# A change to a kernel

A Trainium2 kernel in raw Bass. Each change is traced through the code before it is run; then its result is given, and at the end why.

## The inputs

From the reference program:

~~~python
kernel_name = 'mk_prb_d2_jaxref_r4_2d0a06'
~~~

The reference program's inputs, by name, type and shape:

~~~text
L0_attn_seq_embeddings: float32 [8, 1024, 256]
L0_attn_in_proj_w: float32 [1024, 256]
L0_attn_conv_w: float32 [512, 1, 4]
L0_attn_conv_b: float32 [512]
L0_attn_x_proj_w: float32 [96, 512]
L0_attn_dt_proj_w: float32 [512, 64]
L0_attn_dt_proj_b: float32 [512]
L0_attn_A_log: float32 [512, 16]
L0_attn_D: float32 [512]
L0_attn_out_proj_w: float32 [256, 512]
L0_attn_ffn_w1: float32 [1024, 256]
L0_attn_ffn_b1: float32 [1024]
L0_attn_ffn_w2: float32 [256, 1024]
L0_attn_ffn_b2: float32 [256]
L0_ffn_scores: float32 [1024, 8]
L0_ffn_expert_weights: float32 [1024, 2]
L0_ffn_top_experts: int32 [1024, 2]
L0_ffn_w1: float32 [256, 2048]
L0_ffn_w2: float32 [2048, 256]
L1_attn_qkv_w: float32 [256, 768]
L1_attn_qkv_b: float32 [768]
L1_attn_w1_write: float32 [256, 64]
L1_attn_w2_write: float32 [256, 64]
L1_attn_w1_read: float32 [256, 64]
L1_attn_w2_read: float32 [256, 64]
L1_attn_memv_w: float32 [256, 256]
L1_attn_memv_b: float32 [256]
L1_attn_memg_w: float32 [256, 16]
L1_attn_memg_b: float32 [16]
L1_attn_mem_scale: float32 [16]
L1_attn_out_w: float32 [256, 256]
L1_attn_out_b: float32 [256]
L1_attn_J: float32 [6, 6]
L1_attn_decays: float32 [16]
L1_ffn_W1: float32 [1024, 256]
L1_ffn_b1: float32 [1024]
L1_ffn_W2: float32 [256, 1024]
L1_ffn_b2: float32 [256]
L1_ffn_scale: float32 []
~~~

## The kernel

This version passes the check below. Parts that the changes do not touch are left out, as marked.

~~~python
from contextlib import ExitStack
import concourse.bass as bass
from concourse import mybir
F32 = mybir.dt.float32
F32R = mybir.dt.float32r
BF16 = mybir.dt.bfloat16
ALU = mybir.AluOpType
ACT = mybir.ActivationFunctionType
AX_X = mybir.AxisListType.X
P = 128
B, S, D = 8, 1024, 256
NT = S // P
KD = D // P
HALF = 512
NC = S // HALF
TC = HALF // P
DI, NS, DTR, NCONV = 512, 16, 64, 4
MI = DI // P
FF = 1024
MF = FF // P
ME = 2048 // P
H, DH, NG = 16, 16, 8
VC = 2 * (DH + 1)
VW = 64
SLOTS = 3
VP = 32
VC1 = DH + 1
NPQ = 21
FCH = 3
FR = 7 * H
EPS = 1e-5
LN_UNITS = [("xt", c, k) for c in range(NC) for k in range(KD)]
WEIGHTS = [("in", KD * 2 * DI), ("xproj", MI * (DTR + 2 * NS)), ("dt", DI), ("oproj", MI * D), ("qk", KD * 2 * D), ("ta", KD * 464), ("tb", KD * 320), ("out", KD * D),
           ("g1", KD * FF), ("g2", MF * D), ("f1", KD * FF), ("f2", MF * D)]
PARAMS = [("convw", MI * NCONV), ("convb", MI), ("dtb", MI), ("alog", MI * NS), ("dskip", MI), ("fb1", MF),
# ... lines 36 to 38 left out
def columns(layout):
    at, out = 0, {}
    for name, n in layout:
        out[name] = (at, at + n)
        at += n
    return out, at
W_AT, W_ALL_COLS = columns(WEIGHTS)
W_COLS = W_AT["f1"][0]
P_AT, P_COLS = columns(PARAMS)
def ring_plan(units, orders=None):
    plan, owner, turn = {}, {}, {"a": {}, "v": {}}
    for name, _, drainers in units if orders is None else ():
# ... lines 51 to 54 left out
        for who, order in orders.items():
# ... lines 56 to 69 left out
def moe_pre0(i):
    if i in (1, 2, 3, 4):
        return [("xm", 0, i - 1)]
    if i in (5, 6, 7, 8):
        return [("cv", 0, i - 5)]
    if i in (9, 10, 11, 12):
        return [("res", 0, i - 9)]
    if i == ME + 2:
        return [("xd", 0)]
    if ME + 4 <= i < ME + 4 + MI:
        return [("dl", 0, i - ME - 4)]
    return []
def prelude_units():
    out = [("xt", 0, c, k) for c in range(NC) for k in range(KD)]
    for i in range(NC * ME):
        out += moe_pre0(i) + [("moe", i // ME, i % ME)]
    return out
NH = B * NC
ND = 2
MD = MI // ND
STEPS = ND * NS * MD
GROUPS = ND * NS
BC_SLOTS = 4
DRIVE_SLOTS = 3
DECAY_BANKS = (2, 3, 4, 5)
SIDE_BANKS = (6, 7)
MOE_BANKS = (2, 3, 4)
W_SLOTS = 4
POOL_STATES = (0, 4, 8, 12)
def step_of(j, e, n, d):
    return ((j * ND + e) * NS + n) * MD + d
def group_of(j, e, n):
    return (j * ND + e) * NS + n
def by_pool(n):
    return n in POOL_STATES
def pool_group(j, e, n):
    return (j * ND + e) * len(POOL_STATES) + POOL_STATES.index(n)
def weighs_to(k):
    pairs, n, d = k // (NS * MD), k // MD % NS, k % MD
    return (pairs * (NS - len(POOL_STATES)) + n - sum(m < n for m in POOL_STATES)) * MD + (0 if by_pool(n) else d)
def piece_of(j, e, u, d):
    n = u - sum(m + 1 < u for m in POOL_STATES)
    return ((j * ND + e) * (NS + 1 - len(POOL_STATES)) + n) * MD + d
# ... lines 113 to 145 left out
PASSES = {"xt": 0.55, "xm": 2, "cv": 4, "yt": 0.55, "res": 2, "m": 4, "xd": 4, "h": 2, "dl": 1, "o": 4.5,
          "mu": 0.2, "var": 0.2}
PER_STEP = 1.42
DRAINS = {"o": "v", "mu": "v", "var": "v"}
def side_times():
    at, out = 0.0, []
    for i in range(NH + 2):
        at = max(at, float(i * STEPS))
        for unit in side_units(i):
            long = PASSES[unit[0]] / PER_STEP
            edge = (int(at) // (NS * MD) + 1) * NS * MD
            if long > 1 and at + long > edge + 0.5:
                at = edge + 1.0
            out.append((unit, at, at + long))
            at += long
    return out
def put(table, at, task, end=NH * STEPS):
    table.setdefault(min(int(at), end), []).append(task)
SIDE = side_times()
PE_AT, ACT_AT, DVE_AT, POOL_AT, SP_AT = {}, {}, {}, {}, {}
put(SP_AT, NH * GROUPS, ("again", B - 1), NH * GROUPS)
for _unit, _from, _to in SIDE:
    _kind, _j = _unit[0], _unit[1]
# ... lines 169 to 193 left out
    if _kind == "res" and _unit[2] == TC - 1:
        put(ACT_AT, _to + 7, ("silu_g", _j))
    if _kind == "xd":
        put(SP_AT, (_to + 6) / 2 + 3, ("rows", _j), NH * GROUPS)
    if _kind == "dl" and _unit[2] == MI - 1:
        put(ACT_AT, _to + 6, ("soft", _j))
        for _e in range(ND):
            put(POOL_AT, (_to + 7 + 4 * _e) / 2 + 3, ("du", _j, _e), NH * GROUPS)
    if _kind == "h" and _unit[2] == MF - 1:
        put(ACT_AT, _to + 6, ("gelu", _j))
put(SP_AT, 8, ("fetch", 1), NH * GROUPS)
put(SP_AT, (2 * STEPS + 6) / 2 + 3, ("fetch", 2), NH * GROUPS)
put(SP_AT, ((NH - 1) * STEPS + 6) / 2 + 3, ("again", B - 2), NH * GROUPS)
for _b in range(1, B):
    for _t in range(NT):
        put(DVE_AT, (_b * NC - 2) * STEPS + 36 + _t, ("stats", _b, _t))
        put(ACT_AT, (_b * NC - 2) * STEPS + 56 + _t, ("norm", _b, _t))
# ... lines 211 to 215 left out
def layer0_units():
    side = turn = 0
    out = []
    for unit in prelude_units() + [u for u, _, _ in SIDE]:
        if unit[0] == "moe":
            out.append((unit, [MOE_BANKS[turn % len(MOE_BANKS)]], "a"))
            turn += 1
        else:
            out.append((unit, [SIDE_BANKS[side % len(SIDE_BANKS)]], DRAINS.get(unit[0], "a")))
            side += 1
    return out
def max_chunks():
    return [(it, ch) for it in range(NT) for ch in range(it // TC + 1)]
def exp_chunks():
    return [(jt, ch) for ch in range(NC) for jt in range(TC * (ch + 1))]
def max_width(it, ch):
    return min(HALF, (it + 1) * P - ch * HALF)
def exp_width(jt, ch):
    return min(HALF, (ch + 1) * HALF - jt * P)
UNITS = len(exp_chunks())
ROW = NG * UNITS
PAIRS = B * NG
RING_COLS = 4 * S + HALF
EXPS = [(g, jt, ch) for g in range(PAIRS) for jt, ch in exp_chunks()]
def exps_plan():
    plan, at = [], 0
    for _, jt, ch in EXPS:
        width = 2 * exp_width(jt, ch)
        if at + width > RING_COLS:
            at = 0
        need = max([n // 2 + 1 for n, (a, w, _) in enumerate(plan) if n >= len(plan) - 24 and a < at + width
                    and at < a + w], default=0)
        plan.append((at, width, need))
        at += width
    return plan
EXPS_AT = exps_plan()
EXP_AT = {e: n for n, e in enumerate(EXPS)}
def last_exp(g):
    return ("st", g, NT - 1, NC - 1)
WIDE_BANKS = ([4, 5], [6, 7])
DENSE_BANKS = ([0], [1], [3])
PV_BANK = 2
SCORES = {P: 0.26, 2 * P: 0.32, 3 * P: 0.37, HALF: 0.43}
LENGTH = {"xt": 0.55, "qk": 1.8, "pa": 1.6, "pb": 1.35, "lt": 0.5, "jw": 0.6, "fw": 0.5, "fr": 0.5, "ms": 2.2,
          "zt": 0.55, "wo": 1.8, "e1": 0.35, "e2": 0.7, "f1": 1.85, "o": 3.55}
EMPTY_A = {"xt": 0.61, "qk": 0.69, "pa": 0.55, "pb": 0.24, "lt": 0.6, "jw": 0.49, "zt": 0.6, "f1": 0.69, "mt": 0.27}
EMPTY_V = {"qk": 0.75, "pa": 0.6, "pb": 0.43, "fw": 1.42, "fr": 0.75, "ms": 0.22, "e1": 0.75, "e2": 0.75, "o": 0.42,
           "wo": 0.68, "mt": 0.28, "ot": 1.1}
LEAD = 20
LAG = 4
SPANS = {"early": (-40, -26), "late": (-28, 4), "second": (12, 20), "mlp": (10, 80), "close": (8, 16)}
def layer1_tasks():
    tasks, before, place = {}, {}, {}
    def add(engine, unit, length, tick, *after, late=0.06):
        kind = (engine, unit[0])
        tasks[(engine,) + unit] = (length, tick, [a for a in after + (before.get(kind),) if a], late)
        before[kind] = (engine,) + unit
    def spread(units, first, span):
        total, at = sum(LENGTH[u[0]] for u in units), 0.0
        for u in units:
            place[u] = first + span[0] + (span[1] - span[0]) * at / total
            at += LENGTH[u[0]]
    def dense(unit, *after, a=(), v=()):
        kind = unit[0]
        add("p", unit, LENGTH[kind], place[unit], *after)
        if kind in EMPTY_A:
            add("a", unit, EMPTY_A[kind], place[unit], ("p",) + unit, *a)
        if kind in EMPTY_V:
            add("v", unit, EMPTY_V[kind], place[unit], (("a" if kind == "qk" else "p"),) + unit, *v)
    def tiles(*kind):
        return [kind + (c, k) for c in range(NC) for k in range(KD)]
    def project(n):
        for i in range(2):
            for c in range(NC):
                a = [("s", "stack", g) for g in range(max(0, 4 * n - SLOTS), 4 * n)] if i + c == 0 else []
                dense(("qk", n, i, c), ("a", "xt", n // 2, c, KD - 1), a=a)
        for g in range(4 * n, 4 * n + 4):
            add("s", ("stack", g), 8.8, g * UNITS - LEAD - 8, ("v", "qk", n, 1, NC - 1),
                ("p",) + last_exp(g - SLOTS) if g >= SLOTS else None, late=2.6)
# ... lines 295 to 414 left out
    for name, (_, _, after, _) in tasks.items():
# ... lines 416 to 420 left out
    free, orders, banks, held = {e: 0.0 for e in "pavgs"}, {e: [] for e in "pavgs"}, {}, {}
    for _ in tasks:
# ... lines 423 to 431 left out
        start, _, name = best
        length, _, _, late = tasks[name]
# ... lines 434 to 441 left out
        elif e in "av" and unit in held:
# ... lines 443 to 453 left out
PE_ORDER, ACT_ORDER, DVE_ORDER, POOL_ORDER, SP_ORDER = [L1_ORDERS[e] for e in "pavgs"]
def layer1_units():
    out = []
    for unit in PE_ORDER:
        if unit in L1_BANKS:
            out.append((unit, L1_BANKS[unit], "".join(who for who, order in (("a", ACT_SET), ("v", DVE_SET)) if unit in order)))
    return out
ACT_SET, DVE_SET = set(ACT_ORDER), set(DVE_ORDER)
L0_PLAN = ring_plan(layer0_units())
L1_PLAN = ring_plan(layer1_units(), {"a": ACT_ORDER, "v": DVE_ORDER})
def build(nc, x_in, w_in, p_in, moe1_in, moe2_in, resid, out):
    ctx = ExitStack()
    with ctx:
        def sb(name, shape, dt=F32, where=ctx):
            return where.enter_context(nc.sbuf_tensor(name, shape, dt))
        def sem(name):
            return ctx.enter_context(nc.semaphore(name))
        p_all = sb("p_all", [P, P_COLS])
        arena_at = -(-nc.sbuf_base // 32) * 32
        arena_end = nc.sbuf_usable_end // 32 * 32
        sb("arena", [P, (arena_end - arena_at) // 4])
        def place(at, *buffers):
            views = []
            for name, shape, *dt in buffers:
                views.append(nc.alloc_sbuf_tensor_at(name, shape, dt[0] if dt else F32, offset=at))
                n = 4
                for extent in shape[1:]:
                    n *= extent
                at += -(-n // 32) * 32
            assert at <= arena_end, (at, arena_end)
            return views + [at]
        def param(name):
            a, b = P_AT[name]
            return p_all[:, a:b]
        ident = param("ident")
        L0_COLS = W_AT["qk"][0]
        bc_wide, drive, heavy, held, after_scan = place(
            arena_at, ("bc_wide", [P, BC_SLOTS, 2, HALF]), ("drive", [P, DRIVE_SLOTS, MD, HALF]),
            ("heavy", [P, W_SLOTS, HALF]), ("held", [P, MD, HALF]))
        (w_l0, w_mlp0, taps, neg_a, ew_sum, ln_stats, ln_mv, ln_rstd, ln_shift, row_stats, row_mv, row_q, carry, tail,
         x_row0, mix, xT0, raw_at) = place(
            after_scan, ("w_l0", [P, L0_COLS]), ("w_mlp0", [P, W_ALL_COLS - W_COLS]), ("taps", [P, MI, NCONV, P]),
            ("neg_a", [P, MI * NS]), ("ew_sum", [P, NT]), ("ln_stats", [P, NT, 6]), ("ln_mv", [P, NT, 2]),
            ("ln_rstd", [P, NT]), ("ln_shift", [P, NT]), ("row_stats", [P, NT, 6]), ("row_mv", [P, 2]),
            ("row_q", [P, 8]), ("carry", [P, ND, NS, MD]), ("tail", [P, MI, NCONV - 1]),
            ("x_row0", [P, NT, D]), ("mix", [P, NT, D]), ("xT0", [P, KD, S]))
        raw, xd_rows, mT, xm0, delta0, du0, gate0, gate1, par1_at = place(
            raw_at, ("raw", [P, MI, NCONV - 1 + HALF]), ("xd_rows", [DTR + 2 * NS, HALF]), ("mT", [P, KD, HALF]),
            ("xm0", [P, MI, HALF]), ("delta0", [P, MI, HALF]), ("du0", [P, MI, HALF]), ("gate0", [P, TC, DI]),
            ("gate1", [P, TC, DI]))
        xm1, delta1, du1, h0, _ = place(
            par1_at, ("xm1", [P, MI, HALF]), ("delta1", [P, MI, HALF]), ("du1", [P, MI, HALF]), ("h0", [P, MF, HALF]))
        yT, _ = place(raw_at, ("yT", [P, MI, HALF]))
        moe2, moe_h, _ = place(par1_at, ("moe2", [P, ME, D]), ("moe_h", [P, 3, HALF]))
        moe1, _ = place(par1_at + 3 * MI * HALF * 4, ("moe1", [P, KD, ME * P]))
        xm, delta, du, gate = (xm0, xm1), (delta0, delta1), (du0, du1), (gate0, gate1)
        w_up0 = w_mlp0[:, 0:KD * FF].rearrange("p (k n) -> p k n", k=KD)
        w_down0 = w_mlp0[:, KD * FF:].rearrange("p (k n) -> p k n", k=MF)
        bc_dram = nc.dram_tensor("bc_dram", (NH, NS, 2, HALF), F32, kind="Internal").ap()
        (w_l1, x_row, xn1, xT, ident_b, mask_b, ln1_stats, ln1_mv, ln1_rstd, l1_at) = place(
            arena_at, ("w_l1", [P, W_COLS - L0_COLS]), ("x_row", [P, NT, D]), ("xn1", [P, NT, D]),
            ("xT", [P, 2, KD, S + 1]), ("ident_b", [P, P], BF16), ("mask_b", [P, P], BF16),
            ("ln1_stats", [P, NT, 6]), ("ln1_mv", [P, NT, 2]), ("ln1_rstd", [P, NT]))
        assert arena_at + 4 * (W_COLS - L0_COLS) <= after_scan
        def weight(name, k=None):
            a, b = W_AT[name]
            v = w_l0[:, a:b] if b <= L0_COLS else w_l1[:, a - L0_COLS:b - L0_COLS]
            return v if k is None else v.rearrange("p (k n) -> p k n", k=k)
# ... lines 522 to 535 left out
        linesT, jlines, _ = place(lines_at, ("linesT", [6 * H, HALF]), ("jlines", [P, TC, H, 6]))
        square, _ = place(lines_at, ("square", [P, TC, 2 * H, 6]))
        prod = xn1[0:FR, 0:FCH * HALF // D, :].rearrange("p a d -> p (a d)").rearrange("p (c n) -> p c n", c=FCH)
        g1, g2, h_at = place(body_at, ("g1", [P, KD, FF]), ("g2", [P, MF, D]))
        h1, _ = place(h_at, ("h1", [P, MF, HALF]))
        zT, _ = place(h_at, ("zT", [P, KD, S]))
        ps = ctx.enter_context(nc.psum_tensor("ps", [P, 8, 512], F32))
        def acc_tile(tt):
            return ps[:, tt // 2, (tt % 2) * D:(tt % 2 + 1) * D]
        def state_bank(k):
            return ps[:, DECAY_BANKS[k % len(DECAY_BANKS)], :]
        def of_pair(tile, e):
            return tile[:, e * MD * P:(e + 1) * MD * P]
# ... lines 549 to 551 left out
        weights1_in = sem("weights1_in")
# ... lines 553 to 566 left out
        tail_done = sem("tail_done")
        raw_done = sem("raw_done")
        xm_silu = sem("xm_silu")
        gate_silu = sem("gate_silu")
        softplus_done = sem("softplus_done")
        bc_saved = sem("bc_saved")
        bc_in = [sem(f"bc_in{i}") for i in range(BC_SLOTS)]
        du_done = sem("du_done")
        skip_done = sem("skip_done")
        decay_done = sem("decay_done")
        driven = sem("driven")
        scanned = sem("scanned")
        weighed = sem("weighed")
        carried = sem("carried")
        piece_added = sem("piece_added")
        held_weighed = sem("held_weighed")
        held_carried = sem("held_carried")
        held_added = sem("held_added")
# ... lines 585 to 645 left out
        def claim(plan, unit):
            banks, _, need, _ = plan[unit]
            if need["a"]:
                nc.tensor.wait_ge(drained_a, need["a"])
            if need["v"]:
                nc.tensor.wait_ge(drained_v, need["v"])
            return ps[:, banks[0]:banks[-1] + 1, :].rearrange("p b n -> p (b n)")
        def full(eng, plan, unit):
            banks, ready, _, _ = plan[unit]
            eng.wait_ge(ring_filled, ready)
            return ps[:, banks[0]:banks[-1] + 1, :].rearrange("p b n -> p (b n)")
        def drained(eng, plan, unit, who):
            eng.wait_ge(drained_a if who == "a" else drained_v, plan[unit][3][who])
        chain = {"v": 0, "a": 0, "p": 0}
        def link(who, ins):
            chain[who] += 1
            signal = {"v": chain_v, "a": chain_a, "p": chain_p}[who]
            ins.then_inc(signal, 1)
            {"v": nc.vector, "a": nc.scalar, "p": nc.gpsimd}[who].wait_ge(signal, chain[who])
        def end_round(eng, n, leader=False):
            chain.update(v=0, a=0, p=0)
            eng.sem_inc(round_done, 1)
            if leader:
                eng.wait_ge(round_done, 5)
                for one in per_round + [round_done]:
                    eng.sem_clear(one)
                eng.sem_inc(round_go, 1)
            else:
                eng.wait_ge(round_go, n)
                eng.sem_inc(round_seen, 1)
        def loads(n, clears):
            use = n // SLOTS
            return 96 * (use + 1) + (32 * use if clears else 0)
        def wide(ap, middle):
            return ap.unsqueeze(1).broadcast_to([ap.shape[0], middle, ap.shape[1]])
        def tokens(t, n=P, shift=1):
            return slice(shift + t * P, shift + t * P + n)
        def products(eng, dst, c6):
            by_q = dst[:, :, :].rearrange("p t (q h) -> p t q h", h=H)
            at = 0
            for p in range(6):
                n = 6 - p
                last = eng.tensor_tensor(by_q[:, :, at:at + n, :],
                                         c6[:, :, :, p].unsqueeze(2).broadcast_to([P, TC, n, H]),
                                         c6[:, :, :, p:6].rearrange("p t h q -> p t q h"), ALU.mult)
                at += n
            return last
        block = ctx.enter_context(nc.Block())
        @block.sync
        def _(sp):
# ... lines 696 to 702 left out
            def keep_rows(j):
                drained(sp, L0_PLAN, ("xd", j), "a")
                sp.dma_start(bc_dram[j].rearrange("n w t -> w n t"), xd_rows[DTR:, :]).then_inc(bc_saved, 16)
            keep_rows(0)
            sp.wait_ge(acc_read, 2 * NC)
            sp.dma_start(resid[0].rearrange("(t p) d -> p t d", p=P), mix[:, :, :]).then_inc(x0_stored, 16)
            def row_task(task):
                kind, b = task[0], task[1]
                if kind == "rows":
                    keep_rows(b)
                elif kind == "again":
                    drained(sp, L0_PLAN, ("xt", min(b + 2, B - 1), NC - 1, KD - 1), "a")
                    if b == 0:
                        sp.wait_ge(x0_stored, 16)
                    else:
                        sp.wait_ge(joined, TC * b)
                    source = resid[0] if b == 0 else x_in[b]
                    sp.dma_start(x_row0[:, :, :], source.rearrange("(t p) d -> p t d", p=P)).then_inc(x_again, 16)
                elif kind == "keep":
                    sp.wait_ge(joined, TC * (b + 1))
                    sp.dma_start(resid[b + 1].rearrange("(t p) d -> p t d", p=P), mix[:, :, :]).then_inc(x_kept, 16)
                elif kind == "fetch":
                    drained(sp, L0_PLAN, ("xt", b - 1, NC - 1, KD - 1), "a")
                    if b >= 3:
                        sp.wait_ge(joined, TC * (b - 2))
                    sp.dma_start(x_row0[:, :, :], x_in[b].rearrange("(t p) d -> p t d", p=P)).then_inc(x_fetched, 16)
            for g in range(NH * GROUPS):
                for task in SP_AT.get(g, ()):
                    row_task(task)
                j, n = g // GROUPS, g % NS
                if g >= BC_SLOTS:
                    old = g - BC_SLOTS
                    sp.wait_ge(driven, old + 1)
                    if by_pool(old % NS):
                        sp.wait_ge(held_weighed, pool_group(old // GROUPS, old // NS % ND, old % NS) + 1)
                    else:
                        sp.wait_ge(weighed, weighs_to(MD * (old + 1)))
                sp.wait_ge(bc_saved, 16 * (j + 1))
                sp.dma_start(bc_wide[:, g % BC_SLOTS, :, :], bc_dram[j, n:n + 1].broadcast_to([P, 2, HALF]))\
                  .then_inc(bc_in[g % BC_SLOTS], 16)
            sp.wait_ge(piece_added, piece_of(NH, 0, 0, 0))
            sp.dma_start(w_l1[:, :], w_in[:, L0_COLS:W_COLS]).then_inc(weights1_in, 16)
            for task in SP_AT[NH * GROUPS]:
                row_task(task)
            sp.wait_ge(x_kept, 16 * B)
            end_round(sp, 1, leader=True)
            plan = L1_PLAN
            sp.wait_ge(setup1_p, 1)
            for task in SP_ORDER:
# ... lines 752 to 769 left out
                elif kind == "stack":
# ... lines 771 to 774 left out
                    if n >= SLOTS:
                        full(sp, plan, last_exp(n - SLOTS))
                        for row in (48, 112):
                            sp.dma_start(qs[row:row + 2, slot, :].bitcast(F32).rearrange("p (i d) -> p i d", d=D),
                                         zero_rows.bitcast(F32).unsqueeze(1).broadcast_to([2, S // D, D]))\
                              .then_inc(q_in[slot], 16)
                    for half in range(2):
                        for hi, lo, dst, signal, order in ((q_hi, q_lo, qs, q_in, "hhl"), (k_hi, k_lo, ks, k_in, "hlh")):
                            j = 2 * (n % 4) + half
                            for r, part in enumerate(order):
                                src = hi if part == "h" else lo
                                row = 64 * half + DH * r
                                sp.dma_start(dst[row:row + DH, slot, :].bitcast(F32),
                                             src[DH * j:DH * (j + 1), :].bitcast(F32)).then_inc(signal[slot], 16)
                elif kind == "maxima":
                    for who in "av":
# ... lines 791 to 806 left out
        def _(pe):
            mm, tp = nc.tensor.matmul, nc.tensor.transpose
            def mlp_down(plan, unit, tag_hidden, down, first, last_one):
                drained(pe, plan, unit, "a")
                for tt in range(TC):
                    last = mm(acc_tile(tt), tag_hidden[:, tt * P:(tt + 1) * P], down, start=(first and tt % 2 == 0),
                              stop=last_one, skip_group_check=True)
                last.then_inc(h_read, 1)
# ... lines 815 to 910 left out
            def add_y(j, e, u, d):
                slot = piece_of(j, e, u, d) % W_SLOTS
                for t in range(TC):
                    last = mm(acc_tile(t)[:, d * P:(d + 1) * P], heavy[:, slot, t * P:(t + 1) * P], ident,
                              is_transpose=True, start=(u == 0 and d == 0 and t % 2 == 0), stop=(u == NS),
                              skip_group_check=True)
                last.then_inc(piece_added, 1)
            def add_held(j, e, n):
                pe.wait_ge(held_weighed, pool_group(j, e, n) + 1)
                for d in range(MD):
                    for t in range(TC):
                        last = mm(acc_tile(t)[:, d * P:(d + 1) * P], held[:, d, t * P:(t + 1) * P], ident,
                                  is_transpose=True, start=False, stop=False, skip_group_check=True)
                last.then_inc(held_added, 1)
            for k in range(NH * STEPS):
                j, e, n, d = k // STEPS, k // (NS * MD) % ND, k // MD % NS, k % MD
                for unit in PE_AT.get(k, ()):
                    side(unit)
                if n == 0 and d == 0:
                    if k:
                        pe.wait_ge(y_gated, TC * (j * ND + e))
                    for i in range(MD):
                        pe.wait_ge(skip_done, (j * ND + e) * MD + i + 1)
                        add_y(j, e, 0, i)
                if not by_pool(n):
                    pe.wait_ge(weighed, weighs_to(k) + 1)
                    add_y(j, e, n + 1, d)
                if d == MD - 1 and n >= 2 and by_pool(n - 2):
                    add_held(j, e, n - 2)
            for unit in PE_AT[NH * STEPS]:
                side(unit)
            end_round(pe, 1)
            pe.wait_ge(weights1_in, 16)
            pe.wait_ge(setup1_a, 2)
            pe.wait_ge(setup1_v, 3)
            pe.wait_ge(setup1_p, 1)
            plan = L1_PLAN
            def attend(e):
                kind, g = e[0], e[1]
                slot, use, b = g % SLOTS, g // SLOTS, g // NG
                if kind == "sm":
                    it, ch = e[2], e[3]
                    both = claim(plan, e)
                    if it == 0:
                        pe.wait_ge(q_in[slot], loads(g, True))
                        pe.wait_ge(k_in[slot], loads(g, False))
                    n, diagonal = max_width(it, ch), it // TC == ch
                    for i in range(2):
# ... lines 959 to 972 left out
                elif kind == "st":
                    jt, ch = e[2], e[3]
                    both = claim(plan, e)
                    if jt == 0 and ch == 0:
                        pe.wait_ge(neg_in[slot], 32 * (use + 1))
                    n = exp_width(jt, ch)
                    at = (ch + 1) * HALF - n
# ... lines 980 to 1108 left out
            def f(out_, in_, func, **kw):
                return nc.scalar.activation(out_, in_, func, **kw)
# ... lines 1111 to 1118 left out
            def norm_tile(b, t):
                act.wait_ge(scale_done, b + 1)
                act.wait_ge(offset_done, b + 1)
                f(x_row0[:, t, :], x_row0[:, t, :], ACT.Identity, scale=ln_rstd[:, t:t + 1],
                  bias=ln_shift[:, t:t + 1]).then_inc(norm_done, 1)
# ... lines 1124 to 1313 left out
        def _(dve):
            V = nc.vector
# ... lines 1316 to 1401 left out
            def weigh(k):
                j, e, n, d = k // STEPS, k // (NS * MD) % ND, k // MD % NS, k % MD
                g, piece = k // MD, piece_of(j, e, n + 1, d)
                dve.wait_ge(scanned, k + 1)
                if d == 0 and piece + 1 >= W_SLOTS:
                    dve.wait_ge(piece_added, piece - W_SLOTS + 2)
                V.tensor_tensor(heavy[:, piece % W_SLOTS, :], bc_wide[:, g % BC_SLOTS, 1, :], state_bank(k),
                                ALU.mult).then_inc(weighed, 1)
            def gate_pair(j, e):
                dve.wait_ge(piece_added, piece_of(j, e + 1, 0, 0))
                dve.wait_ge(held_added, len(POOL_STATES) * (j * ND + e + 1))
                dve.wait_ge(gate_silu, j + 1)
                for t in range(TC):
                    part = of_pair(gate[j % 2][:, t, :], e)
                    V.tensor_tensor(part, acc_tile(t), part, ALU.mult).then_inc(y_gated, 1)
            for k in range(NH * STEPS):
                j, e, n, d = k // STEPS, k // (NS * MD) % ND, k // MD % NS, k % MD
                g = k // MD
                for task in DVE_AT.get(k, ()):
                    row_task(task)
                if d == 0:
                    dve.wait_ge(driven, g + 1)
                dve.wait_ge(decay_done, k + 1)
                if by_pool(n) and d == 0:
                    if pool_group(j, e, n):
                        dve.wait_ge(held_added, pool_group(j, e, n))
                    if j % NC:
                        dve.wait_ge(held_carried, (j // NC * ND + e) * len(POOL_STATES) + POOL_STATES.index(n) + 1)
                V.tensor_tensor_scan(held[:, d, :] if by_pool(n) else state_bank(k), state_bank(k), drive[:, g % DRIVE_SLOTS, d, :],
                                     carry[:, e, n, d:d + 1] if j % NC else 0.0, ALU.mult, ALU.add)\
                    .then_inc(scanned, 1)
                if n == 0 and d == 1 and g:
                    gate_pair((g - 1) // GROUPS, (g - 1) // NS % ND)
                if k and not by_pool((k - 1) // MD % NS):
                    weigh(k - 1)
# ... lines 1437 to 1450 left out
            def attend(e):
                kind, g = e[0], e[1]
                h = 2 * (g % NG)
                if kind == "sm":
# ... lines 1455 to 1458 left out
                    into = smax[:, h:h + 2, it] if it < TC else smax2[:, :, it - TC, ch]
                    V.tensor_reduce(into, both, AX_X, ALU.max).then_inc(drained_v, 1)
                    if it == NT - 1 and ch == NC - 1:
                        drained(dve, plan, e, "v")
                        V.tensor_reduce(smax[:, h:h + 2, TC:], smax2[:, :, :, :], AX_X, ALU.max).then_inc(maxed, 1)
                elif kind == "mt":
                    drained(dve, plan, e, "a")
                    V.scalar_tensor_tensor(neg_lo, full(dve, plan, e)[0:2 * NT, 0:P], -1.0, neg_hi.bitcast(F32),
                                           ALU.mult, ALU.subtract).then_inc(drained_v, 1)
                elif kind == "ot":
                    bank = full(dve, plan, e).rearrange("p (t e h d) -> p t e h d", t=NT, e=2, h=2)[:, :, :, :, 0:VC1]
# ... lines 1470 to 1476 left out
            for task in DVE_ORDER:
# ... lines 1478 to 1563 left out
                elif kind == "ms":
                    tiles = slice(TC * task[2], TC * (task[2] + 1))
                    V.tensor_tensor(mem_in[:, tiles, :],
                                    full(dve, plan, task)[:, 0:TC * H].rearrange("p (t h) -> p t h", t=TC),
                                    wide(param("mscale"), TC), ALU.mult).then_inc(drained_v, 1)
                elif kind == "gate":
                    c = task[2]
# ... lines 1571 to 1581 left out
                elif kind == "e1":
                    at = slice(task[2] * D, (task[2] + 1) * D)
                    V.scalar_tensor_tensor(g1[:, :, at], full(dve, plan, task).rearrange("p (k n) -> p k n", k=KD), scale,
                                           weight("g1", KD)[:, :, at], ALU.mult, ALU.add).then_inc(drained_v, 1)
                elif kind == "e2":
                    at = slice(task[2] * D // 4, (task[2] + 1) * D // 4)
                    V.scalar_tensor_tensor(g2[:, :, at], full(dve, plan, task).rearrange("p (m n) -> p m n", m=MF), scale,
                                           weight("g2", MF)[:, :, at], ALU.mult, ALU.add).then_inc(drained_v, 1)
                elif kind == "bias":
                    dve.wait_ge(resid_in, 16 * (b + 1))
                    V.tensor_tensor(x_row[:, :, :], x_row[:, :, :], wide(param("outb"), NT), ALU.add).then_inc(biased, 1)
                elif kind == "o":
                    t = TC * task[2] + task[3]
# ... lines 1595 to 1605 left out
        def _(pool):
            G = nc.gpsimd
            def row_task(task):
                kind, j, i = task
                if kind == "du":
                    pool.wait_ge(softplus_done, j + 1)
                    pool.wait_ge(xm_silu, j + 1)
                    if j >= 2:
                        pool.wait_ge(driven, GROUPS * (j - 1))
                    pair = slice(i * MD, (i + 1) * MD)
                    G.tensor_tensor(du[j % 2][:, pair, :], delta[j % 2][:, pair, :], xm[j % 2][:, pair, :], ALU.mult)\
                        .then_inc(du_done, 1)
                else:
                    two = slice(2 * i, 2 * i + 2)
                    pool.wait_ge(centred, j + 1)
                    pool.wait_ge(x_again, 16 * (j + 1))
                    G.tensor_tensor(mix[:, two, :], mix[:, two, :], x_row0[:, two, :], ALU.add).then_inc(joined, 1)
            def weigh_held(g):
                j, e, n = g // GROUPS, g // NS % ND, g % NS
                pool.wait_ge(scanned, MD * (g + 1))
                if j % NC == 0:
                    G.tensor_copy(carry[:, e, n, :], held[:, :, HALF - 1]).then_inc(held_carried, 1)
                    pool.wait_ge(held_carried, (j // NC * ND + e) * len(POOL_STATES) + POOL_STATES.index(n) + 1)
                G.tensor_tensor(held[:, :, :], held[:, :, :], wide(bc_wide[:, g % BC_SLOTS, 1, :], MD), ALU.mult)\
                    .then_inc(held_weighed, 1)
            for e in range(ND):
                row_task(("du", 0, e))
            for g in range(NH * GROUPS):
                j, e, n = g // GROUPS, g // NS % ND, g % NS
                if g >= DRIVE_SLOTS and by_pool((g - DRIVE_SLOTS) % NS):
                    weigh_held(g - DRIVE_SLOTS)
                for task in POOL_AT.get(g, ()):
                    row_task(task)
                pool.wait_ge(du_done, ND * j + e + 1)
                pool.wait_ge(bc_in[g % BC_SLOTS], 16 * (g // BC_SLOTS + 1))
                if g >= DRIVE_SLOTS:
                    pool.wait_ge(scanned, MD * (g - DRIVE_SLOTS + 1))
                G.tensor_tensor(drive[:, g % DRIVE_SLOTS, :, :], du[j % 2][:, e * MD:(e + 1) * MD, :],
                                wide(bc_wide[:, g % BC_SLOTS, 0, :], MD), ALU.mult).then_inc(driven, 1)
                if n == 0:
                    for d in range(MD):
                        piece, m = piece_of(j, e, 0, d), e * MD + d
                        if piece >= W_SLOTS:
                            pool.wait_ge(piece_added, piece - W_SLOTS + 1)
                        G.tensor_scalar(heavy[:, piece % W_SLOTS, :], xm[j % 2][:, m, :], param("dskip")[:, m:m + 1],
                                        None, ALU.mult).then_inc(skip_done, 1)
            for task in POOL_AT[NH * GROUPS]:
                row_task(task)
# ... lines 1654 to 1659 left out
            G.memset(ones, 1.0).then_inc(setup1_p, 1)
            pool.wait_ge(setup1_p, 1)
            plan = L1_PLAN
            for task in POOL_ORDER:
# ... lines 1664 to 1672 left out
                elif kind == "join":
                    b, g = n // NG, n % NG
                    pool.wait_ge(summed, n + 1)
                    pool.wait_ge(gates_read, NC * (b + 1))
                    G.tensor_tensor(total[:, :, :, 0:DH], total[:, :, :, 0:DH],
                                    rden[:, :, :].unsqueeze(3).broadcast_to([P, NT, 2, DH]), ALU.mult)\
                        .then_inc(joined1, 1)
                    pool.wait_ge(joined1, n + 1)
                    part = z[:, b % 2, :, g * 2 * DH:(g + 1) * 2 * DH].rearrange("p t (h d) -> p t h d", h=2)
                    G.tensor_tensor(part, part, total[:, :, :, 0:DH], ALU.add)\
                        .then_inc(z_done, 1)
                elif kind == "outer":
                    t = task[2]
                    drained(pool, plan, ("pb", n, t), "a")
                    if NT * n + t >= 2:
                        pool.wait_ge(lines_read, NT * n + t - 1)
                    left = pt1[:, t % TC, :].rearrange("p (l i) -> p l i", i=4)
                    right = pt2[:, t % TC, :].rearrange("p (l i) -> p l i", i=4)
                    G.tensor_tensor(outer[:, t % 2], left.unsqueeze(3).broadcast_to([P, 2 * H, 4, 4]),
                                    right.unsqueeze(2).broadcast_to([P, 2 * H, 4, 4]), ALU.mult).then_inc(outer_done, 1)
                elif kind in ("feat_r", "feat_w"):
                    c = task[2]
                    if c:
                        full(pool, plan, ("fr", n, c - 1, FCH - 1))
                    if kind == "feat_r":
                        pool.wait_ge(lines_done, NC * n + c + 1)
                        products(G, feat_r, lines[:, c, :, H:2 * H, :]).then_inc(feat_r_done, 1)
                    else:
# ... lines 1701 to 1703 left out
def _slices(w):
    k = w.shape[0] // P
    return w.reshape(k, P, -1).transpose(1, 0, 2).reshape(P, -1)
def _cols(v):
    return v.reshape(-1, P).T
def kernel(**inputs):
# ... lines 1710 to 1714 left out
    def everywhere(v):
        return np.broadcast_to(v.reshape(1, -1), (P, v.size))
    def padded(m):
        out = np.zeros((P, m.shape[1]), f32)
        out[:m.shape[0]] = m
        return out
# ... lines 1721 to 1772 left out
    args = [nc.dram_tensor(k, v.shape, mybir.dt.from_np(v.dtype), kind="ExternalInput").ap()
            for k, v in arrays.items()]
    resid = nc.dram_tensor("resid", (B + 1, S, D), F32, kind="Internal").ap()
    out = nc.dram_tensor("out", (B, S, D), F32, kind="ExternalOutput").ap()
# ... lines 1777 to 1779 left out
~~~

## The check

Each version is built for the chip and then run in the instruction-level simulator with its race detector on. The run must end, and the outputs must be finite and agree with the reference within bounds. A version can fail by a data race, a semaphore race, a deadlock, NaN or inf, wrong values, a read of memory that it has not written, or a refusal by the build. The simulator fills memory that was never written with NaN and refuses most reads of bytes that still belong to an earlier tile.

## Change 1, to the kernel above

~~~diff
--- before.py
+++ after.py
@@ -89,12 +89,15 @@
 MD = MI // ND
 STEPS = ND * NS * MD
 GROUPS = ND * NS
-BC_SLOTS = 4
+B_SLOTS = 3
+C_SLOTS = 5
+C_LATER = 3
+HELD_SLOTS = 2
 DRIVE_SLOTS = 3
 DECAY_BANKS = (2, 3, 4, 5)
 SIDE_BANKS = (6, 7)
 MOE_BANKS = (2, 3, 4)
-W_SLOTS = 4
+W_SLOTS = 6
 POOL_STATES = (0, 4, 8, 12)
 def step_of(j, e, n, d):
     return ((j * ND + e) * NS + n) * MD + d
@@ -197,10 +200,11 @@
         put(SP_AT, (_to + 6) / 2 + 3, ("rows", _j), NH * GROUPS)
     if _kind == "dl" and _unit[2] == MI - 1:
         put(ACT_AT, _to + 6, ("soft", _j))
-        for _e in range(ND):
-            put(POOL_AT, (_to + 7 + 4 * _e) / 2 + 3, ("du", _j, _e), NH * GROUPS)
     if _kind == "h" and _unit[2] == MF - 1:
         put(ACT_AT, _to + 6, ("gelu", _j))
+for _j in range(1, NH):
+    put(POOL_AT, _j * GROUPS - 6, ("du", _j, 0), NH * GROUPS)
+    put(POOL_AT, _j * GROUPS + 3, ("du", _j, 1), NH * GROUPS)
 put(SP_AT, 8, ("fetch", 1), NH * GROUPS)
 put(SP_AT, (2 * STEPS + 6) / 2 + 3, ("fetch", 2), NH * GROUPS)
 put(SP_AT, ((NH - 1) * STEPS + 6) / 2 + 3, ("again", B - 2), NH * GROUPS)
@@ -487,9 +491,9 @@
             return p_all[:, a:b]
         ident = param("ident")
         L0_COLS = W_AT["qk"][0]
-        bc_wide, drive, heavy, held, after_scan = place(
-            arena_at, ("bc_wide", [P, BC_SLOTS, 2, HALF]), ("drive", [P, DRIVE_SLOTS, MD, HALF]),
-            ("heavy", [P, W_SLOTS, HALF]), ("held", [P, MD, HALF]))
+        b_wide, c_wide, drive, heavy, after_scan = place(
+            arena_at, ("b_wide", [P, B_SLOTS, HALF]), ("c_wide", [P, C_SLOTS, HALF]),
+            ("drive", [P, DRIVE_SLOTS, MD, HALF]), ("heavy", [P, W_SLOTS, HALF]))
         (w_l0, w_mlp0, taps, neg_a, ew_sum, ln_stats, ln_mv, ln_rstd, ln_shift, row_stats, row_mv, row_q, carry, tail,
          x_row0, mix, xT0, raw_at) = place(
             after_scan, ("w_l0", [P, L0_COLS]), ("w_mlp0", [P, W_ALL_COLS - W_COLS]), ("taps", [P, MI, NCONV, P]),
@@ -497,16 +501,17 @@
             ("ln_rstd", [P, NT]), ("ln_shift", [P, NT]), ("row_stats", [P, NT, 6]), ("row_mv", [P, 2]),
             ("row_q", [P, 8]), ("carry", [P, ND, NS, MD]), ("tail", [P, MI, NCONV - 1]),
             ("x_row0", [P, NT, D]), ("mix", [P, NT, D]), ("xT0", [P, KD, S]))
-        raw, xd_rows, mT, xm0, delta0, du0, gate0, gate1, par1_at = place(
+        raw, xd_rows, mT, xm0, delta0, du, gate0, gate1, par1_at = place(
             raw_at, ("raw", [P, MI, NCONV - 1 + HALF]), ("xd_rows", [DTR + 2 * NS, HALF]), ("mT", [P, KD, HALF]),
-            ("xm0", [P, MI, HALF]), ("delta0", [P, MI, HALF]), ("du0", [P, MI, HALF]), ("gate0", [P, TC, DI]),
+            ("xm0", [P, MI, HALF]), ("delta0", [P, MI, HALF]), ("du", [P, 2, MD, HALF]), ("gate0", [P, TC, DI]),
             ("gate1", [P, TC, DI]))
-        xm1, delta1, du1, h0, _ = place(
-            par1_at, ("xm1", [P, MI, HALF]), ("delta1", [P, MI, HALF]), ("du1", [P, MI, HALF]), ("h0", [P, MF, HALF]))
+        xm1, delta1, h0, held, _ = place(
+            par1_at, ("xm1", [P, MI, HALF]), ("delta1", [P, MI, HALF]), ("h0", [P, MF, HALF]),
+            ("held", [P, HELD_SLOTS, MD, HALF]))
         yT, _ = place(raw_at, ("yT", [P, MI, HALF]))
         moe2, moe_h, _ = place(par1_at, ("moe2", [P, ME, D]), ("moe_h", [P, 3, HALF]))
         moe1, _ = place(par1_at + 3 * MI * HALF * 4, ("moe1", [P, KD, ME * P]))
-        xm, delta, du, gate = (xm0, xm1), (delta0, delta1), (du0, du1), (gate0, gate1)
+        xm, delta, gate = (xm0, xm1), (delta0, delta1), (gate0, gate1)
         w_up0 = w_mlp0[:, 0:KD * FF].rearrange("p (k n) -> p k n", k=KD)
         w_down0 = w_mlp0[:, KD * FF:].rearrange("p (k n) -> p k n", k=MF)
         bc_dram = nc.dram_tensor("bc_dram", (NH, NS, 2, HALF), F32, kind="Internal").ap()
@@ -570,7 +575,8 @@
         gate_silu = sem("gate_silu")
         softplus_done = sem("softplus_done")
         bc_saved = sem("bc_saved")
-        bc_in = [sem(f"bc_in{i}") for i in range(BC_SLOTS)]
+        b_in = [sem(f"b_in{i}") for i in range(B_SLOTS)]
+        c_in = [sem(f"c_in{i}") for i in range(C_SLOTS)]
         du_done = sem("du_done")
         skip_done = sem("skip_done")
         decay_done = sem("decay_done")
@@ -726,20 +732,27 @@
                     if b >= 3:
                         sp.wait_ge(joined, TC * (b - 2))
                     sp.dma_start(x_row0[:, :, :], x_in[b].rearrange("(t p) d -> p t d", p=P)).then_inc(x_fetched, 16)
+            def load_c(g):
+                old, slot = g - C_SLOTS, g % C_SLOTS
+                if old >= 0 and by_pool(old % NS):
+                    sp.wait_ge(held_weighed, pool_group(old // GROUPS, old // NS % ND, old % NS) + 1)
+                elif old >= 0:
+                    sp.wait_ge(weighed, weighs_to(MD * (old + 1)))
+                sp.dma_start(c_wide[:, slot, :], bc_dram[g // GROUPS, g % NS, 1].unsqueeze(0).broadcast_to([P, HALF]))\
+                  .then_inc(c_in[slot], 16)
             for g in range(NH * GROUPS):
                 for task in SP_AT.get(g, ()):
                     row_task(task)
                 j, n = g // GROUPS, g % NS
-                if g >= BC_SLOTS:
-                    old = g - BC_SLOTS
-                    sp.wait_ge(driven, old + 1)
-                    if by_pool(old % NS):
-                        sp.wait_ge(held_weighed, pool_group(old // GROUPS, old // NS % ND, old % NS) + 1)
-                    else:
-                        sp.wait_ge(weighed, weighs_to(MD * (old + 1)))
                 sp.wait_ge(bc_saved, 16 * (j + 1))
-                sp.dma_start(bc_wide[:, g % BC_SLOTS, :, :], bc_dram[j, n:n + 1].broadcast_to([P, 2, HALF]))\
-                  .then_inc(bc_in[g % BC_SLOTS], 16)
+                if g >= B_SLOTS:
+                    sp.wait_ge(driven, g - B_SLOTS + 1)
+                sp.dma_start(b_wide[:, g % B_SLOTS, :], bc_dram[j, n, 0].unsqueeze(0).broadcast_to([P, HALF]))\
+                  .then_inc(b_in[g % B_SLOTS], 16)
+                if g >= C_LATER:
+                    load_c(g - C_LATER)
+            for g in range(NH * GROUPS - C_LATER, NH * GROUPS):
+                load_c(g)
             sp.wait_ge(piece_added, piece_of(NH, 0, 0, 0))
             sp.dma_start(w_l1[:, :], w_in[:, L0_COLS:W_COLS]).then_inc(weights1_in, 16)
             for task in SP_AT[NH * GROUPS]:
@@ -916,10 +929,11 @@
                               skip_group_check=True)
                 last.then_inc(piece_added, 1)
             def add_held(j, e, n):
-                pe.wait_ge(held_weighed, pool_group(j, e, n) + 1)
+                order = pool_group(j, e, n)
+                pe.wait_ge(held_weighed, order + 1)
                 for d in range(MD):
                     for t in range(TC):
-                        last = mm(acc_tile(t)[:, d * P:(d + 1) * P], held[:, d, t * P:(t + 1) * P], ident,
+                        last = mm(acc_tile(t)[:, d * P:(d + 1) * P], held[:, order % HELD_SLOTS, d, t * P:(t + 1) * P], ident,
                                   is_transpose=True, start=False, stop=False, skip_group_check=True)
                 last.then_inc(held_added, 1)
             for k in range(NH * STEPS):
@@ -935,8 +949,8 @@
                 if not by_pool(n):
                     pe.wait_ge(weighed, weighs_to(k) + 1)
                     add_y(j, e, n + 1, d)
-                if d == MD - 1 and n >= 2 and by_pool(n - 2):
-                    add_held(j, e, n - 2)
+                if d == MD - 1 and n >= 3 and by_pool(n - 3):
+                    add_held(j, e, n - 3)
             for unit in PE_AT[NH * STEPS]:
                 side(unit)
             end_round(pe, 1)
@@ -1405,7 +1419,9 @@
                 dve.wait_ge(scanned, k + 1)
                 if d == 0 and piece + 1 >= W_SLOTS:
                     dve.wait_ge(piece_added, piece - W_SLOTS + 2)
-                V.tensor_tensor(heavy[:, piece % W_SLOTS, :], bc_wide[:, g % BC_SLOTS, 1, :], state_bank(k),
+                if d == 0:
+                    dve.wait_ge(c_in[g % C_SLOTS], 16 * (g // C_SLOTS + 1))
+                V.tensor_tensor(heavy[:, piece % W_SLOTS, :], c_wide[:, g % C_SLOTS, :], state_bank(k),
                                 ALU.mult).then_inc(weighed, 1)
             def gate_pair(j, e):
                 dve.wait_ge(piece_added, piece_of(j, e + 1, 0, 0))
@@ -1422,12 +1438,13 @@
                 if d == 0:
                     dve.wait_ge(driven, g + 1)
                 dve.wait_ge(decay_done, k + 1)
+                into = held[:, pool_group(j, e, n) % HELD_SLOTS, d, :] if by_pool(n) else state_bank(k)
                 if by_pool(n) and d == 0:
-                    if pool_group(j, e, n):
-                        dve.wait_ge(held_added, pool_group(j, e, n))
+                    if pool_group(j, e, n) >= HELD_SLOTS:
+                        dve.wait_ge(held_added, pool_group(j, e, n) - HELD_SLOTS + 1)
                     if j % NC:
                         dve.wait_ge(held_carried, (j // NC * ND + e) * len(POOL_STATES) + POOL_STATES.index(n) + 1)
-                V.tensor_tensor_scan(held[:, d, :] if by_pool(n) else state_bank(k), state_bank(k), drive[:, g % DRIVE_SLOTS, d, :],
+                V.tensor_tensor_scan(into, state_bank(k), drive[:, g % DRIVE_SLOTS, d, :],
                                      carry[:, e, n, d:d + 1] if j % NC else 0.0, ALU.mult, ALU.add)\
                     .then_inc(scanned, 1)
                 if n == 0 and d == 1 and g:
@@ -1610,10 +1627,10 @@
                 if kind == "du":
                     pool.wait_ge(softplus_done, j + 1)
                     pool.wait_ge(xm_silu, j + 1)
-                    if j >= 2:
-                        pool.wait_ge(driven, GROUPS * (j - 1))
+                    if j * ND + i >= 2:
+                        pool.wait_ge(driven, NS * (j * ND + i - 1))
                     pair = slice(i * MD, (i + 1) * MD)
-                    G.tensor_tensor(du[j % 2][:, pair, :], delta[j % 2][:, pair, :], xm[j % 2][:, pair, :], ALU.mult)\
+                    G.tensor_tensor(du[:, i, :, :], delta[j % 2][:, pair, :], xm[j % 2][:, pair, :], ALU.mult)\
                         .then_inc(du_done, 1)
                 else:
                     two = slice(2 * i, 2 * i + 2)
@@ -1622,26 +1639,28 @@
                     G.tensor_tensor(mix[:, two, :], mix[:, two, :], x_row0[:, two, :], ALU.add).then_inc(joined, 1)
             def weigh_held(g):
                 j, e, n = g // GROUPS, g // NS % ND, g % NS
+                states = held[:, pool_group(j, e, n) % HELD_SLOTS, :, :]
                 pool.wait_ge(scanned, MD * (g + 1))
+                pool.wait_ge(c_in[g % C_SLOTS], 16 * (g // C_SLOTS + 1))
                 if j % NC == 0:
-                    G.tensor_copy(carry[:, e, n, :], held[:, :, HALF - 1]).then_inc(held_carried, 1)
+                    G.tensor_copy(carry[:, e, n, :], states[:, :, HALF - 1]).then_inc(held_carried, 1)
                     pool.wait_ge(held_carried, (j // NC * ND + e) * len(POOL_STATES) + POOL_STATES.index(n) + 1)
-                G.tensor_tensor(held[:, :, :], held[:, :, :], wide(bc_wide[:, g % BC_SLOTS, 1, :], MD), ALU.mult)\
+                G.tensor_tensor(states, states, wide(c_wide[:, g % C_SLOTS, :], MD), ALU.mult)\
                     .then_inc(held_weighed, 1)
             for e in range(ND):
                 row_task(("du", 0, e))
             for g in range(NH * GROUPS):
                 j, e, n = g // GROUPS, g // NS % ND, g % NS
-                if g >= DRIVE_SLOTS and by_pool((g - DRIVE_SLOTS) % NS):
-                    weigh_held(g - DRIVE_SLOTS)
                 for task in POOL_AT.get(g, ()):
                     row_task(task)
                 pool.wait_ge(du_done, ND * j + e + 1)
-                pool.wait_ge(bc_in[g % BC_SLOTS], 16 * (g // BC_SLOTS + 1))
+                pool.wait_ge(b_in[g % B_SLOTS], 16 * (g // B_SLOTS + 1))
                 if g >= DRIVE_SLOTS:
                     pool.wait_ge(scanned, MD * (g - DRIVE_SLOTS + 1))
-                G.tensor_tensor(drive[:, g % DRIVE_SLOTS, :, :], du[j % 2][:, e * MD:(e + 1) * MD, :],
-                                wide(bc_wide[:, g % BC_SLOTS, 0, :], MD), ALU.mult).then_inc(driven, 1)
+                G.tensor_tensor(drive[:, g % DRIVE_SLOTS, :, :], du[:, e, :, :],
+                                wide(b_wide[:, g % B_SLOTS, :], MD), ALU.mult).then_inc(driven, 1)
+                if g >= DRIVE_SLOTS and by_pool((g - DRIVE_SLOTS) % NS):
+                    weigh_held(g - DRIVE_SLOTS)
                 if n == 0:
                     for d in range(MD):
                         piece, m = piece_of(j, e, 0, d), e * MD + d
~~~

### Trace

1. The diff, in order.
 - Constants: `BC_SLOTS = 4` becomes `B_SLOTS = 3`, `C_SLOTS = 5`, `C_LATER = 3`, `HELD_SLOTS = 2`; `W_SLOTS` goes from 4 to 6.
 - `POOL_AT`: the `du` tasks move to 32j-6 (pair 0) and 32j+3 (pair 1).
 - SBUF: `bc_wide` splits into `b_wide` and `c_wide`; `du0`/`du1` become one `du`; `held` gets two slots and moves behind `h0`.
 - Semaphores: `bc_in` x4 becomes `b_in` x3 and `c_in` x5.
 - Sync: separate B and C loads, with C three groups later.
 - PE: `add_held` takes a slot and runs at `n - 3`.
 - DVE: `weigh` waits on `c_in`; the scan writes `into`, and its `held_added` wait is relaxed by a slot.
 - Pool: new `du` wait; `weigh_held` waits on `c_in` and comes after `drive`.

2. Space, in bytes per partition. Before: 16384 + 12288 + 8192 + 4096 = 40960. After: 6144 + 10240 + 12288 + 12288 = 40960, so `after_scan` stays. `du` is 2·2·512·4 = 8192, as `du0` was, so `par1_at` stays. Tail before: 8192·3 + 16384 = 40960; after: 8192 + 8192 + 16384 + 8192 = 40960. No limit moves. Four semaphores are added; the total is in lines left out.

3. New aliases in the tail. `moe2` covers 0-16384, `moe_h` 16384-22528, `moe1` 24576-40960. `h0` is now 16384-32768 and `held` 32768-40960, so `held` lies on the second half of `moe1`. Does the first scan into `held` overtake a prelude read of `moe1`? The scan at k=0 waits `driven >= 1` and `decay_done >= 1`. The decay goes to bank 2, and `MOE_BANKS = (2, 3, 4)` are filled by PE from `moe1` and drained by "a", the ScalarE. The last MoE unit, number 31, sits in bank 3, and unit 30 in bank 2. The printed plan puts `prelude_units()` ahead of `SIDE`, and `full` waits `ring_filled`. With the drains ahead of the decays on the same queue, `decay_done` carries the end of the `moe1` reads. The exact ACT lines are left out, but the banks themselves demand the drain of unit 30 before the first decay into bank 2, and that of unit 31 before the first decay into bank 3. `h0` over `moe_h` is filled from later PE results; the Trainium skill's TensorE page says matmuls complete in program order, so the `moe_h` reads are over.

4. B slots. Group g=3 reuses slot 0 and waits `driven >= 1`; g=100 waits 98; g=511 waits 509. `driven` rises once per group after the read. Pool waits `b_in[g % 3] >= 16*(g//3+1)`: g=3 gives 32. The second DMA on that slot is issued only after the first was waited for, so no wait is met by another DMA's increments.

5. C slots. `load_c(g)` waits for the reader of g-5: g=5 has old=0, by Pool, `held_weighed >= 1`; g=6 has old=1, `weighed >= weighs_to(4)`. `weighs_to(4)` has n=2, minus one pool state, times 2, giving 2, which are steps 2 and 3. The last three loads, 509 to 511, follow the loop. Readers: `weigh` waits at d=0, d=1 follows on the same queue, and Pool waits in `weigh_held`. Every group has one reading engine, and it waited before the slot was freed. Closed for races.

6. Does the late C load make a cycle? DVE at k=2g+1 needs C(g), issued at SP iteration g+3 behind b(g+3), which waits `driven >= g+1`; the scan of 2g already needed that. C(g) also waits for the reader of g-5, long past. For g=29, iteration 32 waits `bc_saved >= 32`, the row store of j=1; its task sits at `(_to + 6) / 2 + 3`. A task at SP iteration G is now needed by DVE step 2G-5, about `_to + 7`, while the xd drain belongs before about `_to + 6`. ACT at that point needs only banks freed four steps back. No cycle shows; the drain placement is left out.

7. The `du` buffer. du(j,i) overwrites what groups 32(j-1)+16i through +15 read, and the last of those leaves `driven` at 16(2j+i-1), which is the wait. For j=1: 16 and 32; at j=15: 464 and 480. The tasks sit at 32j-6 and 32j+3, where 32j-6 and 32j+3 drives have been issued, so neither wait blocks on its own future. Needed: `du_done >= 2j+1` at g=32j, and 2j+2 at g=32j+16; both tasks precede.

8. Is `softplus_done >= j+1` reachable at Pool iteration 32j-6? With Pool stopped there, DVE can scan through 64j-13 and ACT can run to about 64j-10. C(32j-7) needs SP iteration 32j-4, which waits `driven >= 32j-6`, satisfied. So the `soft` task must sit at or before about 64j-9, or the engines stop. It sits at the end of `dl` plus 6. `side_units` is left out. Work without `h` and `o` is about 51 passes, about 36 steps; with `h` first it would be about 47 plus gaps. The first order leaves ample room, the second would be near the edge. Not decidable from the printed lines, and nothing printed shows a failure.

9. `heavy` with six slots. Pool piece 26 waits `piece_added >= 21`, so piece 20 is done, six earlier. In `weigh`, piece 6 waits for 2, covering pieces 0 and 1 for d=0 and d=1. Piece 4 needs none: slots 4 and 5 are fresh. The wait at piece 26 needs only n=13 weighed, which does not depend on that Pool iteration's skip.

10. `held`. Pool group 2 waits `held_added >= 1`, freeing slot 0; group 127 waits 126. `add_held` runs at n=3, 7, 11, 15, all inside the pair. At n=15, d=1 it needs `weigh_held` of n=12, at Pool iteration n=15, needing `scanned` through n=12 and C(n=12) at the same SP iteration. The scan of the next pool state does not wait on that one. `add_held` now follows `stop=True`; does it still add? The skill's PSUM page says `last_mm` has no observable effect, and `start=False` keeps the bits. `gate_pair` waits `held_added >= 4*(...)`, so it reads after this last write.

11. Pool order within `weigh_held`: the carry copy is waited for before the in-place multiply. `states` is `[P, 2, 512]`, `carry[:, e, n, :]` is `[P, 2]`. All operands are SBUF, legal for GpSimd. The DMA source repeats a `[512]` row, which a source may do.

12. Weighing up. No certain fault was found. The riskiest new access is the k=0 scan into `held` over `moe1`, closed by `decay_done` behind the MoE drains. The remaining doubt is the fixed Pool position 32j-6 against the hidden `dl` placement. The forecast is a pass.

Verdict before the run: it passes the check (chance of passing: 77 in 100).

### Result

The version failed with a data race.

~~~text
RaceCondition: Single-core race (core 0)
WRITE(w_l1_86) without proper synchronization with prior op READ(c_wide_50) which is Pool instruction #833, but this WRITE is only synchronized with Pool instructions through #832. The current op is SDMA packets on HWDGE queue of SP (qSPDynamicHW) engines 0,1,2,3,4,5,6,7,8,9,10,11,12,13,14,15 (#1069 on engine 0).
Prior Instruction I-49110 :  PL TensorTensor wait:S[c_in3]>=1632 out=[dt.float32@held_81_set+1024:[[2048, 128], [1, 1024]]] in=[dt.float32@held_81_set+1024:[[2048, 128], [1, 1024]], dt.float32@c_wide_50_set+1536:[[2560, 128], [0, 2], [1, 512]]] op=AluOpType.mult  update:S[held_weighed]++1
Current Instruction I-2779 :  SP DMACopy wait:S[piece_added]>=832 out=[dt.float32@w_l1_86_set:[[7200, 128], [1, 7200]]] in=[dt.float32@in_weights_set+3968:[[15264, 128], [1, 7200]]] queue=qSPDynamicHW mode=Copy oob_is_err=True cce_op=AluOpType.bypass single_packet=False ant_dge_precooked=True  update:S[weights1_in]+=16
  Fi
~~~

## Trying a fix

The writer is the Sync load of `w_l1`, which waits only for `piece_added` 832, `piece_of(NH, 0, 0, 0)`. The reader is Pool's `weigh_held(508)`: group 508 takes C slot 3 at count 16·102 = 1632 and pool group 127, `held` slot 1. `w_l1` spans arena bytes 0-28800, `c_wide` 6144-16384. Before the change, PE ran the last `add_held` at n=14, so its `held_weighed` wait preceded piece 832. The change to `n - 3` puts it at n=15, d=1, behind `add_y`'s last increment; 832 no longer implies the multiply ended. Sync's loads reach only `held_weighed` 127, at `load_c(509)`. The repair must order the load behind count 128. A wait at the load does this and keeps the later `add_held`. The printed gate already waits on `held_added`.

~~~diff
--- before.py
+++ after.py
@@ -755,4 +755,5 @@
                 load_c(g)
             sp.wait_ge(piece_added, piece_of(NH, 0, 0, 0))
+            sp.wait_ge(held_weighed, pool_group(NH, 0, 0))
             sp.dma_start(w_l1[:, :], w_in[:, L0_COLS:W_COLS]).then_inc(weights1_in, 16)
             for task in SP_AT[NH * GROUPS]:
~~~

`pool_group(NH, 0, 0)` is 16·2·4 = 128, the count that the multiply of group 508 raises. Pool reaches it in iteration 511, and its C load was issued before Sync's wait, so no cycle arises. The final piece count still covers `heavy`, `drive` and the DVE reads of `c_wide`. No space or semaphore is added. What remains is a fault later in the run, such as wrong values from adding after `stop=True`; that seems unlikely. Chance of passing: 87 in 100.

The patched version passed the check.

The run confirms that ordering the `w_l1` load behind the last held multiply clears the race, and that accumulation after `stop=True` still gives values within bounds. The patched version was not run on a chip. The wait cures the fault: 128 is the count of exactly the reader at risk. It gives up only the racing overlap of load and multiply. Both later positions, of `add_held` and of `weigh_held`, stay. The check found no further fault.

## Why change 1 failed

A phase's last semaphore protects only the work ordered before its final increment. The code shows two such orders before the change: `add_held` stood ahead of the last pieces, and `weigh_held` ahead of the last drive, whose scan those pieces need. The change removed both. Either one alone would have kept the load behind the multiply, so the move to `n - 3`, the only one that the section on the fix names, is half of the cause.

On a chip the DMA could replace C values during the multiply. The Trainium skill's DMA page puts semaphore waits on the issuing sequencer. Actual overlap there is not run.

The trace in hindsight. Step 5 went wrong: "Every group has one reading engine, and it waited before the slot was freed. Closed for races." That covers slots refilled by `load_c`. The last one, `load_c(511)`, covers only the reader of 506, so groups 507 to 511 are freed by no load. Their next writer is the `w_l1` DMA, which no step visited.

Step 2 summed sizes and never asked what layer 1 places at `arena_at`. Step 10 noticed that `add_held` "now follows `stop=True`" but tested only accumulation, not what `piece_added` still covers. Step 11 checked `weigh_held` internally and passed over its move behind `drive`, the second lost order.

The printed lines were enough: `w_l1` placed first at `arena_at`, its `piece_added` wait right under the new trailing `load_c` loop, `add_held` after `add_y` in the same PE iteration, and `weigh_held` after the drive in the same Pool iteration. Step 12 ranked the scan into `held` as the riskiest new access and so carried the same gap. The forecast of a pass falls with step 5.

To carry over. When a change delays a consumer or moves it past the instruction whose semaphore marks the end of a phase, recheck the first write of the next phase over the same bytes against the last users of every slot. Waits inside the slot ring do not cover the final groups.
